# Placement of the second low score diagonal of each couple in the vector engine's statistics and normalise sequence

A Trainium2 kernel in raw Bass, reviewed for correctness before it was run.

## The reference

~~~python
import numpy as np
import jax
import jax.numpy as jnp
def _softmax(x, axis=-1):
    return jax.nn.softmax(x, axis=axis)
def _gelu(x):
    return jax.nn.gelu(x, approximate=True)
def _silu(x):
    return jax.nn.silu(x)
def _sigmoid(x):
    return jax.nn.sigmoid(x)
def _layernorm(x, axis=-1, eps=1e-05):
    m = jnp.mean(x, axis=axis, keepdims=True)
    v = jnp.var(x, axis=axis, keepdims=True)
    return (x - m) / jnp.sqrt(v + eps)
def _scatter_add(tgt, idx, src, axis=0):
    return tgt.at[idx].add(src)
def _segment_sum(src, seg, n):
    return jax.ops.segment_sum(src, seg, n)
kernel_name = 'mk_lm_tower_d1_tok_ids768_r4_1a2ed3'
def setup_inputs(seed: int=0):
    np.random.seed(seed)
    _w = jnp.asarray
    def _rec_inputs():
        import jax
        import jax.numpy as jnp
        _rk = jax.random.key(seed)
        x = jax.random.randint(jax.random.fold_in(_rk, 1), (16, 128), 0, 128, jnp.int32)
        mask_BS_i1_0 = jnp.where(jnp.ones((16, 128), dtype=bool), 1, 0).astype(jnp.int32)
        return (x, mask_BS_i1_0)
    x, mask_BS_i1_0 = _rec_inputs()
    def _L0_tok_setup():
        import jax, jax.numpy as jnp
        import numpy as np
        VOCAB = 8000
        D_MODEL = 192
        MAX_LEN = 128
        TYPE_VOCAB = 2
        PADDING_IDX = 1
        LN_EPS = 1e-12
        key = jax.random.key(seed)
        k1, k2, k3, k4, k5, k6 = jax.random.split(key, 6)
        B, S = (8, 1024)
        x = jax.random.randint(k1, (B, S), 0, MAX_LEN, dtype=jnp.int64)
        token_type_ids = jax.random.randint(k2, (B, S), 0, TYPE_VOCAB, dtype=jnp.int64)
        tok_table = jax.random.normal(k3, (VOCAB, D_MODEL), dtype=jnp.float32) * 0.02
        tok_table = tok_table.at[PADDING_IDX].set(0.0)
        pos_table = jax.random.normal(k4, (MAX_LEN, D_MODEL), dtype=jnp.float32) * 0.02
        type_table = jax.random.normal(k5, (TYPE_VOCAB, D_MODEL), dtype=jnp.float32) * 0.02
        gamma = jnp.ones((D_MODEL,), dtype=jnp.float32)
        beta = jnp.zeros((D_MODEL,), dtype=jnp.float32)
        return {'x': x, 'token_type_ids': token_type_ids, 'tok_table': tok_table, 'pos_table': pos_table, 'type_table': type_table, 'gamma': gamma, 'beta': beta}
    _L0_tok_all = _L0_tok_setup()
    _L0_tok_in = {k: v for k, v in _L0_tok_all.items() if k in ('tok_table', 'pos_table', 'type_table', 'gamma', 'beta')}
    del _L0_tok_all
    def _L0_attn_setup():
        import jax, jax.numpy as jnp
        import numpy as np
        import math
        B, L, DM = (4, 512, 192)
        H = 12
        FD = 16
        HD = DM // H
        EPS = 1e-12
        CHUNK = 128
        def taylor_exp(x):
            d = x.shape[-1]
            r2 = math.sqrt(2.0)
            rd = math.sqrt(float(d))
            rrd = math.sqrt(rd)
            x2 = (x[..., :, None] * x[..., None, :]).reshape(x.shape[:-1] + (d * d,)) / r2
            ones = jnp.ones(x.shape[:-1] + (1,), dtype=x.dtype)
            return jnp.concatenate([ones, x / rrd, x2 / rd], axis=-1)
        def linear_attn_causal(q, k, v, eps):
            b, h, l, D = q.shape
            e = v.shape[-1]
            n = l // CHUNK
            qc = q.reshape(b, h, n, CHUNK, D).transpose(2, 0, 1, 3, 4)
            kc = k.reshape(b, h, n, CHUNK, D).transpose(2, 0, 1, 3, 4)
            vc = v.reshape(b, h, n, CHUNK, e).transpose(2, 0, 1, 3, 4)
            mask = jnp.tril(jnp.ones((CHUNK, CHUNK), dtype=q.dtype))
            def step(carry, xs):
                S, s = carry
                qi, ki, vi = xs
                inner = jnp.einsum('bhcd,bhmd->bhcm', qi, ki) * mask
                num = jnp.einsum('bhcd,bhde->bhce', qi, S) + jnp.einsum('bhcm,bhme->bhce', inner, vi)
                den = jnp.einsum('bhcd,bhd->bhc', qi, s) + jnp.einsum('bhcd,bhcd->bhc', qi, jnp.cumsum(ki, axis=2))
                S = S + jnp.einsum('bhcd,bhce->bhde', ki, vi)
                s = s + ki.sum(axis=2)
                return ((S, s), num / (den + eps)[..., None])
            S0 = jnp.zeros((b, h, D, e), dtype=q.dtype)
            s0 = jnp.zeros((b, h, D), dtype=q.dtype)
            _, y = jax.lax.scan(step, (S0, s0), (qc, kc, vc))
            return y.transpose(1, 2, 0, 3, 4).reshape(b, h, l, e)
        key = jax.random.key(seed)
        k0, k1, k2, k3, k4 = jax.random.split(key, 5)
        hidden_states = jax.random.normal(k0, (B, L, DM), dtype=jnp.float32)
        scale = 1.0 / math.sqrt(DM)
        Wq = jax.random.normal(k1, (DM, H * FD), dtype=jnp.float32) * scale
        Wk = jax.random.normal(k2, (DM, H * FD), dtype=jnp.float32) * scale
        Wv = jax.random.normal(k3, (DM, H * HD), dtype=jnp.float32) * scale
        Wo = jax.random.normal(k4, (H * HD, DM), dtype=jnp.float32) * scale
        return {'hidden_states': hidden_states, 'Wq': Wq, 'Wk': Wk, 'Wv': Wv, 'Wo': Wo}
    _L0_attn_all = _L0_attn_setup()
    _L0_attn_in = {k: v for k, v in _L0_attn_all.items() if k in ('Wq', 'Wk', 'Wv', 'Wo')}
    del _L0_attn_all
    def _L0_ffn_setup():
        import jax, jax.numpy as jnp
        import numpy as np
        B, M, D = (32, 196, 192)
        N, P, H = (64, 1, 768)
        EPS = 1e-12
        def _l2norm(v, axis):
            n = jnp.sqrt(jnp.sum(v * v, axis=axis, keepdims=True))
            return v / jnp.maximum(n, EPS)
        key = jax.random.key(seed)
        ks = jax.random.split(key, 7)
        x = jax.random.normal(ks[0], (B, M, D), dtype=jnp.float32)
        phi = jax.random.normal(ks[1], (D, N, P), dtype=jnp.float32) * (1.0 / D ** 0.5)
        scale = jnp.ones((1,), dtype=jnp.float32)
        w1 = jax.random.normal(ks[2], (N, D, H), dtype=jnp.float32) * (1.0 / D ** 0.5)
        b1 = jnp.zeros((N, H), dtype=jnp.float32)
        w2 = jax.random.normal(ks[3], (N, H, D), dtype=jnp.float32) * (1.0 / H ** 0.5)
        b2 = jnp.zeros((N, D), dtype=jnp.float32)
        return {'x': x, 'phi': phi, 'scale': scale, 'w1': w1, 'b1': b1, 'w2': w2, 'b2': b2}
    _L0_ffn_all = _L0_ffn_setup()
    _L0_ffn_in = {k: v for k, v in _L0_ffn_all.items() if k in ('phi', 'scale', 'w1', 'b1', 'w2', 'b2')}
    del _L0_ffn_all
    return {'x': x, 'mask_BS_i1_0': mask_BS_i1_0, 'L0_tok_tok_table': _L0_tok_in['tok_table'], 'L0_tok_pos_table': _L0_tok_in['pos_table'], 'L0_tok_type_table': _L0_tok_in['type_table'], 'L0_tok_gamma': _L0_tok_in['gamma'], 'L0_tok_beta': _L0_tok_in['beta'], 'L0_attn_Wq': _L0_attn_in['Wq'], 'L0_attn_Wk': _L0_attn_in['Wk'], 'L0_attn_Wv': _L0_attn_in['Wv'], 'L0_attn_Wo': _L0_attn_in['Wo'], 'L0_ffn_phi': _L0_ffn_in['phi'], 'L0_ffn_scale': _L0_ffn_in['scale'], 'L0_ffn_w1': _L0_ffn_in['w1'], 'L0_ffn_b1': _L0_ffn_in['b1'], 'L0_ffn_w2': _L0_ffn_in['w2'], 'L0_ffn_b2': _L0_ffn_in['b2']}
def reference(x, mask_BS_i1_0, L0_tok_tok_table, L0_tok_pos_table, L0_tok_type_table, L0_tok_gamma, L0_tok_beta, L0_attn_Wq, L0_attn_Wk, L0_attn_Wv, L0_attn_Wo, L0_ffn_phi, L0_ffn_scale, L0_ffn_w1, L0_ffn_b1, L0_ffn_w2, L0_ffn_b2):
    import jax
    import jax.numpy as jnp
    def _L0_tok_ref(x, token_type_ids, tok_table, pos_table, type_table, gamma, beta):
        import jax, jax.numpy as jnp
        import numpy as np
        VOCAB = 8000
        D_MODEL = 192
        MAX_LEN = 128
        TYPE_VOCAB = 2
        PADDING_IDX = 1
        LN_EPS = 1e-12
        emb = tok_table[x] + pos_table[x] + type_table[token_type_ids]
        mean = jnp.mean(emb, axis=-1, keepdims=True)
        var = jnp.mean(jnp.square(emb - mean), axis=-1, keepdims=True)
        out = (emb - mean) * jax.lax.rsqrt(var + LN_EPS) * gamma + beta
        return out
    def _L0_attn_ref(hidden_states, Wq, Wk, Wv, Wo):
        import jax, jax.numpy as jnp
        import numpy as np
        import math
        B, L, DM = (4, 512, 192)
        H = 12
        FD = 16
        HD = DM // H
        EPS = 1e-12
        CHUNK = 128
        def taylor_exp(x):
            d = x.shape[-1]
            r2 = math.sqrt(2.0)
            rd = math.sqrt(float(d))
            rrd = math.sqrt(rd)
            x2 = (x[..., :, None] * x[..., None, :]).reshape(x.shape[:-1] + (d * d,)) / r2
            ones = jnp.ones(x.shape[:-1] + (1,), dtype=x.dtype)
            return jnp.concatenate([ones, x / rrd, x2 / rd], axis=-1)
        def linear_attn_causal(q, k, v, eps):
            b, h, l, D = q.shape
            e = v.shape[-1]
            n = l // CHUNK
            qc = q.reshape(b, h, n, CHUNK, D).transpose(2, 0, 1, 3, 4)
            kc = k.reshape(b, h, n, CHUNK, D).transpose(2, 0, 1, 3, 4)
            vc = v.reshape(b, h, n, CHUNK, e).transpose(2, 0, 1, 3, 4)
            mask = jnp.tril(jnp.ones((CHUNK, CHUNK), dtype=q.dtype))
            def step(carry, xs):
                S, s = carry
                qi, ki, vi = xs
                inner = jnp.einsum('bhcd,bhmd->bhcm', qi, ki) * mask
                num = jnp.einsum('bhcd,bhde->bhce', qi, S) + jnp.einsum('bhcm,bhme->bhce', inner, vi)
                den = jnp.einsum('bhcd,bhd->bhc', qi, s) + jnp.einsum('bhcd,bhcd->bhc', qi, jnp.cumsum(ki, axis=2))
                S = S + jnp.einsum('bhcd,bhce->bhde', ki, vi)
                s = s + ki.sum(axis=2)
                return ((S, s), num / (den + eps)[..., None])
            S0 = jnp.zeros((b, h, D, e), dtype=q.dtype)
            s0 = jnp.zeros((b, h, D), dtype=q.dtype)
            _, y = jax.lax.scan(step, (S0, s0), (qc, kc, vc))
            return y.transpose(1, 2, 0, 3, 4).reshape(b, h, l, e)
        b, l, _ = hidden_states.shape
        q = (hidden_states @ Wq).reshape(b, l, H, FD).transpose(0, 2, 1, 3)
        k = (hidden_states @ Wk).reshape(b, l, H, FD).transpose(0, 2, 1, 3)
        v = (hidden_states @ Wv).reshape(b, l, H, HD).transpose(0, 2, 1, 3)
        q = taylor_exp(q)
        k = taylor_exp(k)
        y = linear_attn_causal(q, k, v, EPS)
        y = y.transpose(0, 2, 1, 3).reshape(b, l, H * HD)
        return y @ Wo
    def _L0_ffn_ref(x, phi, scale, w1, b1, w2, b2):
        import jax, jax.numpy as jnp
        import numpy as np
        B, M, D = (32, 196, 192)
        N, P, H = (64, 1, 768)
        EPS = 1e-12
        def _l2norm(v, axis):
            n = jnp.sqrt(jnp.sum(v * v, axis=axis, keepdims=True))
            return v / jnp.maximum(n, EPS)
        xn = _l2norm(x, axis=2)
        phin = scale * _l2norm(phi, axis=0)
        logits = jnp.einsum('bmd,dnp->bmnp', xn, phin)
        d = jax.nn.softmax(logits, axis=1)
        b_, m_, n_, p_ = logits.shape
        c = jax.nn.softmax(logits.reshape(b_, m_, n_ * p_), axis=-1).reshape(b_, m_, n_, p_)
        xs = jnp.einsum('bmd,bmnp->bnpd', xn, d)
        h = jax.nn.gelu(jnp.einsum('bnpd,ndh->bnph', xs, w1) + b1[None, :, None, :], approximate=False)
        ys = jnp.einsum('bnph,nhd->bnpd', h, w2) + b2[None, :, None, :]
        y = jnp.einsum('bnpd,bmnp->bmd', ys, c)
        return y
    h = _L0_tok_ref(x, mask_BS_i1_0, L0_tok_tok_table, L0_tok_pos_table, L0_tok_type_table, L0_tok_gamma, L0_tok_beta)
    h = h + _L0_attn_ref(_layernorm(h, axis=-1), L0_attn_Wq, L0_attn_Wk, L0_attn_Wv, L0_attn_Wo)
    h = h + _L0_ffn_ref(_layernorm(h, axis=-1), L0_ffn_phi, L0_ffn_scale, L0_ffn_w1, L0_ffn_b1, L0_ffn_w2, L0_ffn_b2)
    return h
_drawn_inputs = setup_inputs
def setup_inputs(seed=0):
    import zlib
    import numpy as np
    out = dict(_drawn_inputs(seed))
    spreads = {'L0_tok_gamma': (1.0, 0.2),
     'L0_tok_beta': (0.0, 0.1),
     'L0_ffn_b1': (0.0, 0.8),
     'L0_ffn_b2': (0.0, 0.784)}
    factors = {'L0_ffn_phi': 8.0, 'L0_ffn_w1': 8.0, 'L0_ffn_w2': 8.0}
    for name, (base, spread) in spreads.items():
        noise = np.random.default_rng([zlib.crc32(name.encode()), seed]).standard_normal(out[name].shape)
        drawn = base * np.exp(spread * noise) if base else spread * noise
        out[name] = jnp.asarray(drawn.astype(out[name].dtype))
    for name, factor in factors.items():
        out[name] = (out[name] * factor).astype(out[name].dtype)
    return out
~~~

## The kernel before

This version passed the check below.

Parts that the change does not touch are left out, as marked.

~~~python
from contextlib import ExitStack
import concourse.bass as bass
from concourse import mybir
F32 = mybir.dt.float32
I32 = mybir.dt.int32
U32 = mybir.dt.uint32
ACT = mybir.ActivationFunctionType
ALU = mybir.AluOpType
AX = mybir.AxisListType
P = 128
B, S = 16, 128
D = 192
HD = D // 2
H, FD = 12, 16
HH = H // 2
NE, F = 64, 768
NC, J = 8, 2
NPAIR = NE // 2
G = 8
NG = NE // G
EARLY_NE = NE - 2 * G
GP = G // 2
KT1 = 2 * D // P
KT2 = F // P
SLOTS = 2 * GP
W1C = KT1 * F
W2C = 2 * KT2 * D
SLOT = W1C + W2C
LATE = 7620
TABLES = (8000, 128, 2)
MAGIC = float(0x5F3759DF)
PROJECT = ["XT'", "QK0'", "QK1'"]
ORDER = ["S0", "V", "S1", "PV0", "YT0", "XN~", "LT~", "PV1", "YN0", "XT'", "LN~", "WO0", "YT1", "QK0'", "DT~",
# ... lines 34 to 37 left out
def tower_kernel(nc, x, types, tok_table, pos_table, type_table, gamma, beta, wq, wk, wv, wo, phi, scale,
                 w1, b1, w2, b2, out):
    with ExitStack() as ctx:
        def sb(name, cols, parts=P):
            return ctx.enter_context(nc.sbuf_tensor(name, [parts, cols], F32))
        def sem(name):
            return ctx.enter_context(nc.semaphore(name))
# ... lines 45 to 49 left out
        b1_t = sb("b1_t", KT2 * NE)[:, :].rearrange("p (t n) -> p t n", t=KT2)
        odd = sb("odd", 1)[:, :].bitcast(I32)
        late = sb("late", LATE)
        def carve(tensor, at, sizes):
# ... lines 54 to 79 left out
        EARLY_SLOT = 6
# ... lines 81 to 110 left out
        psum = ctx.enter_context(nc.psum_tensor("psum", [P, 8, 512], F32))
        PV_BANK, Y_BANK, WO_BANK, SHARED_BANK = 3, 4, 5, 6
# ... lines 113 to 140 left out
        shared_free = [sem(f"shared_free{i}") for i in range(2)]
        diag_low = sem("diag_low")
        diag_high = sem("diag_high")
        scores_done = sem("scores_done")
# ... lines 145 to 186 left out
        y_dram = nc.dram_tensor("slot_outputs", [EARLY_NE * B, D], F32, kind="Internal").ap()
        weights_dram = nc.dram_tensor("last_combine_weights", [2 * G, B, S], F32, kind="Internal").ap()
        def order_of(c):
            return PROJECT if c is None else [s for s in ORDER if runs(s, c)]
        def shared(stage, c):
            uses, _ = shared_uses(order_of(c))
# ... lines 193 to 215 left out
        def runs(stage, c):
            if "'" in stage:
                return runs_next(c)
            return runs_prev(c) if "~" in stage else runs_self(c)
        def wait_free(eng, stage, c):
            bank, before = shared(stage, c)
            eng.wait_ge(shared_free[bank], before + 1)
        def diagonal(eng, c, j, g, ready):
            b = c * J + j
            if j == 0:
# ... lines 226 to 249 left out
        def _(sp):
            raw = ids.bitcast(I32)
            sp.dma_start(raw[0:B, 0:S], x).then_inc(ids_loaded, 16)
            sp.dma_start(raw[0:B, S:2 * S], types).then_inc(ids_loaded, 16)
# ... lines 254 to 288 left out
            def refill(i):
                for u in range(2):
# ... lines 291 to 298 left out
                    for half in range(2):
                        for slot in range(GP * u, GP * (u + 1)):
                            sp.wait_ge((w2_loaded[0] if half else w1_loaded)[slot], 16 * (i + 1))
                            load_w2(slot, w2_pairs[bass.ds(i * SLOTS + slot, 1)].squeeze(0), (half,))
            refill(1)
# ... lines 304 to 311 left out
        def _(pool):
# ... lines 313 to 333 left out
            def gather(k):
                rows, landed = (emb_second, gathered_second) if type(k) is int and k == 1 else (emb, gathered)
                if type(k) is not int or k > 1:
                    pool.wait_ge(emb_summed, 1 if type(k) is int and k == 2 else k)
                if type(k) is int:
                    index = id_all[:, :, k * J:(k + 1) * J]
                else:
                    index = id_couple
                    pool.tensor_copy(id_couple, id_all[:, :, bass.ds(k * J, J)]).then_inc(ids_staged, 1)
# ... lines 343 to 359 left out
            def body(c):
                if not runs_self(c):
                    return
                diagonal(pool, c, 1, 1, diag_high)
                if type(c) is not int or c < NC - 3:
                    gather(c + 3)
                if runs_embed(c):
                    scale_shift(c + 2)
                if runs_next(c):
                    diagonal(pool, c + 1, 0, 1, diag_high)
            gather(0)
            gather(1)
            scale_shift(0)
            gather(2)
            scale_shift(1)
            diagonal(pool, 0, 0, 1, diag_high)
            couples(pool, body, peeled=3)
            wait_free(pool, "XS~", NC)
# ... lines 378 to 385 left out
        def _(pe):
            pe.wait_ge(consts_ready, 7)
            def project(stage, c):
# ... lines 389 to 392 left out
                if stage == "XT'":
                    pe.wait_ge(xa_ready, 1 if c is None else c + 2)
                    for half in range(2):
                        for j in range(J):
                            mm = turn(pe, to[0:HD, (half * J + j) * S:(half * J + j + 1) * S],
                                      xa[:, j, half * HD:(half + 1) * HD], P)
                elif stage[:2] == "QK":
                    wait_free(pe, "XT'", c)
                    for half in range(2):
                        at = int(stage[2]) * D + half * HD
                        for k in range(2):
                            mm = pe.matmul(to[0:HD, half * J * S:(half + 1) * J * S], w_qkv[0:HD, k, at:at + HD],
                                           xa_t[0:HD, k, :], start=(k == 0), stop=(k == 1))
                else:
                    for j in range(J):
                        for k in range(2):
# ... lines 409 to 411 left out
            def scores(c, j):
# ... lines 413 to 415 left out
                for m, (bank, g, h0, n) in enumerate([(0, 0, 0, 4), (1, 0, 4, 2), (1, 1, 0, 2), (2, 1, 2, 4)]):
                    pe.wait_ge((diag_low, diag_high)[g], b + 1)
                    if not first(b) and m != 2:
                        pe.wait_ge(squared, 3 * b + (bank - 2))
# ... lines 420 to 458 left out
            def route(stage, c):
# ... lines 460 to 462 left out
                if stage == "XN~":
                    pe.wait_ge(xn_ready, c)
                    for half in range(2):
                        for j in range(J):
                            mm = turn(pe, to[0:HD, (half * J + j) * S:(half * J + j + 1) * S],
                                      xn[:, j, half * HD:(half + 1) * HD], P)
                elif stage == "LT~":
                    wait_free(pe, "XN~", c)
                    for j in range(J):
                        for k in range(2):
                            mm = pe.matmul(to[NE * j:NE * (j + 1), 0:S], phi_n2[0:HD, k, :],
                                           xn_t[0:HD, k, j * S:(j + 1) * S], start=(k == 0), stop=(k == 1),
                                           skip_group_check=True)
                elif stage == "LN~":
                    wait_free(pe, "LT~", c)
                    mm = turn(pe, to[:, 0:P], log_t, P)
                elif stage == "DT~":
                    pe.wait_ge(disp_ready, c)
                    mm = turn(pe, to[:, 0:P], disp, P)
                elif stage == "XS~":
                    wait_free(pe, "DT~", c)
                    for j in range(J):
                        even, oddn = disp_t[:, j, 0:NE:2], disp_t[:, j, 1:NE:2]
                        for rows, tile, lo, hi, rhs in ((slice(0, P), 0, 0, P, even), (slice(0, P), 1, D - P, D, oddn),
                                                        (slice(0, NE), 2, P, D, even), (slice(NE, P), 2, 0, D - P, oddn)):
                            at = (tile * J + j) * NPAIR
                            mm = pe.matmul(to[rows, at:at + NPAIR], xn[:, j, lo:hi], rhs,
                                           start=True, stop=True, skip_group_check=True)
                else:
                    pe.wait_ge(comb_ready, c)
                    for j in range(J):
                        mm = turn(pe, to[:, j * S:(j + 1) * S], comb[:, j].rearrange("p r n -> p (r n)"), P)
                mm.then_inc(shared_full[bank], 1)
            attend = {"S": scores, "PV": weigh, "YT": turn_y, "YN": turn_yn, "WO": project_out}
            def body(c):
                for stage in ORDER:
                    if not runs(stage, c):
                        continue
                    if "'" in stage or stage == "V":
                        project(stage, c)
                    elif "~" in stage:
                        route(stage, c)
                    else:
                        attend[stage[:-1]](c, int(stage[-1]))
            pe.wait_ge(ids_fixed, 1)
            for t in range(3):
                mm = turn(pe, psum[:, Y_BANK, t * B:(t + 1) * B], ids_f[0:B, t, :], B)
            mm.then_inc(ids_turned, 1)
            pe.wait_ge(phi_squared, 1)
            for c in range(2):
                mm = pe.matmul(psum[0:HD, WO_BANK, 0:NE], ones[0:HD, :], phi_sq[0:HD, c, :],
                               start=(c == 0), stop=(c == 1))
            mm.then_inc(phi_summed, 1)
            pe.wait_ge(b1_loaded, 16)
            for t in range(KT2):
                mm = turn(pe, psum[:, PV_BANK, t * NE:(t + 1) * NE], b1_sb[0:NE, t:F:KT2], NE)
            mm.then_inc(b1_turned, 1)
            pe.wait_ge(wqkv_loaded, 48)
            for stage in PROJECT:
                project(stage, None)
            pe.wait_ge(wo_loaded, 16)
            pe.wait_ge(phi_ready, 1)
            pe.wait_ge(b1_ready, 1)
            couples(pe, body)
            def combine_early():
                pe.wait_ge(b2_spread, 1)
                pe.wait_ge(y_loaded, 16)
                pe.wait_ge(weights_spread, 2)
                pe.wait_ge(y_ready, NG - 1)
                for c in range(NC):
                    if c >= 3:
                        pe.wait_ge(early_added, c - 2)
                    for j in range(J):
                        b = c * J + j
                        to = psum[:, 5 + c % 3, j * D:(j + 1) * D]
                        pe.matmul(to, combine_t[:, b, :], slot_out[:, b, :], start=True, stop=False)
                        mm = pe.matmul(to, spread_weights[0][:, b, :], y_sb[0], start=False, stop=True)
                    mm.then_inc(early_combined, 1)
            def group(i, u):
                g = 2 * i + u
                if is_group(i, u, NG - 1):
                    combine_early()
                if type(i) is not int:
                    pe.wait_ge(slots_staged, g - 1)
                elif g == 0:
                    wait_free(pe, "XS~", NC)
                for k in range(GP):
                    pe.wait_ge(w1_loaded[GP * u + k], 16 * (i + 1))
                for kt in range(KT1):
                    for half in range(2):
                        for k in range(GP):
                            columns = slots_t[:, kt, g * GP + k, :] if type(i) is int else staged[u][:, kt, k, :]
                            mm = pe.matmul(psum[32 * k:32 * k + 32, half, 0:F // 2], columns,
                                           w1_slot(GP * u + k)[:, kt, half * (F // 2):(half + 1) * (F // 2)],
                                           start=(kt == 0), stop=(kt == KT1 - 1), skip_group_check=True)
                mm.then_inc(w1_used, 1)
                pe.wait_ge(h_copied, 2 * g + 2)
                for t in range(KT2):
                    mm = turn(pe, psum[:, 2 + t // 4, (t % 4) * P:(t % 4 + 1) * P], h_sb[:, t, :], P)
                    if t in (3, KT2 - 1):
                        mm.then_inc(h_turned, 1)
                if u or not first(i):
                    pe.wait_ge(y_ready, g)
                for t in range(KT2):
                    if t in (0, KT2 // 2):
                        for k in range(GP):
                            pe.wait_ge(w2_loaded[t // (KT2 // 2)][GP * u + k], 16 * (i + 1))
                    if t in (0, 4):
                        pe.wait_ge(act_ready, 2 * g + (1 if t == 0 else 2))
                    for k in range(GP):
                        mm = pe.matmul(psum[32 * k:32 * k + 32, 4, 0:2 * D], act_t[:, t, 32 * k:32 * k + 32],
                                       w2_slot(GP * u + k)[:, :, t, :], start=(t == 0), stop=(t == KT2 - 1),
                                       skip_group_check=True)
                mm.then_inc(w2_used, 1)
            groups(pe, group)
            pe.wait_ge(y_ready, NG)
            pe.wait_ge(early_added, NC)
            for c in range(NC):
                for j in range(J):
                    mm = pe.matmul(psum[:, c, j * D:(j + 1) * D], spread_weights[1][:, c * J + j, :], y_sb[1],
                                   start=True, stop=True)
                mm.then_inc(combined, 1)
        @block.vector
        def _(dve):
            BEFORE, BODY = 81, 32
            base, done = [0], [0]
            def tick(ins):
                done[0] += 1
                ins.then_inc(vec_step, 1)
            def settle():
                dve.wait_ge(vec_step, base[0] + done[0])
            def step(ins):
                tick(ins)
                settle()
            def rsqrt(y, v, t, batch=None):
                tick(dve.tensor_scalar(y.bitcast(I32), v.bitcast(I32), 1, None, ALU.logical_shift_right))
                if batch is not None:
                    diagonal(dve, batch[0], batch[1] + 1, 0, diag_low)
                settle()
                step(dve.tensor_scalar(y.bitcast(I32), y.bitcast(I32), -1.0, MAGIC, ALU.mult, ALU.add))
                for k in range(3):
                    step(dve.scalar_tensor_tensor(out=t, in0=v, scalar=-0.5, in1=y, op0=ALU.mult, op1=ALU.mult))
                    tick(dve.tensor_tensor(t, t, y, ALU.mult))
                    if batch is not None:
                        mask_scores(batch[0], batch[1], k)
                    settle()
                    step(dve.scalar_tensor_tensor(out=y, in0=t, scalar=1.5, in1=y, op0=ALU.add, op1=ALU.mult))
            EMB, ATT, ROU = 0, J, 2 * J
            stats = small[:, 60:96].rearrange("p (j s) -> p j s", s=6)
            mv = small[:, 96:108].rearrange("p (j s) -> p j s", s=2)
            vs, rs, tmp = small[:, 108:116], small[:, 116:124], small[:, 124:132]
            max_d, den_d, rec_d = small[:, 132:133], small[:, 133:134], small[:, 134:135]
            max_c, den_c, rec_c = small[:, 136:138], small[:, 138:140], small[:, 140:142]
            den_y, rec_y = small[:, 142:154], small[:, 154:166]
            def statistics(e, a, r):
                def bn(at, rows):
                    for j in range(J):
                        ins = dve.bn_stats(stats[:, at + j, :], rows(j))
                    return ins
                def row(k):
                    return lambda j: hidden[:, bass.ds(k * J + j, 1), :]
                for k, done_rows in ((e, emb_normed), (a, xa_ready), (r, xn_ready)):
                    if k is not None and not first(k):
                        dve.wait_ge(done_rows, k)
                if e is not None:
                    if type(e) is int and e == 1:
                        rows3 = emb_second
                        dve.wait_ge(gathered_second, 16 * 3 * J)
                    else:
                        rows3 = emb
                        dve.wait_ge(gathered, 16 * 3 * J * (1 if first(e) else e))
                    tick(dve.tensor_tensor(emb_sum, rows3[:, 0], rows3[:, 1], ALU.add))
                if a is not None:
                    dve.wait_ge(hidden_ready, a + 1)
                    apart(dve)
                    ins = bn(ATT, row(a))
                if e is not None:
                    settle()
                    dve.tensor_tensor(emb_sum, emb_sum, rows3[:, 2], ALU.add).then_inc(emb_summed, 1)
                if r is not None:
                    dve.wait_ge(attended, J * (r + 1))
                    apart(dve)
                    ins = bn(ROU, row(r))
                if e is not None:
                    dve.wait_ge(emb_summed, e + 1)
                    apart(dve)
                    ins = bn(EMB, lambda j: emb_sum[:, j, :])
                step(ins)
                apart(dve)
                for at, k in ((ATT, a), (ROU, r), (EMB, e)):
                    if k is not None:
                        for j in range(J):
                            ins = dve.bn_aggr(mv[:, at + j, :], stats[:, at + j, :])
                step(ins)
                if e is not None:
                    tick(dve.tensor_scalar(vs[:, EMB:EMB + J], mv[:, EMB:EMB + J, 1], 1e-12, None, ALU.add))
                if a is not None:
                    tick(dve.tensor_scalar(vs[:, ATT:ATT + J], mv[:, ATT:ATT + J, 1], 1e-5, None, ALU.add))
                if r is not None:
                    tick(dve.tensor_scalar(vs[:, ROU:ROU + J], mv[:, ROU:ROU + J, 1], 1e-5, None, ALU.add))
                    tick(dve.tensor_scalar(vs[:, ROU + J:], mv[:, ROU:ROU + J, 1], float(D), None, ALU.mult))
                settle()
            def normalise(e, a, r, here=None):
                def centre(k, out, source, at, j):
                    return dve.tensor_scalar(out, source, mv[:, at + j, 0:1], rs[:, at + j:at + j + 1],
                                             ALU.subtract, ALU.mult)
                def attention_row(j):
                    if a is not None:
                        ins = centre(a, xa[:, j:j + 1, :], hidden[:, bass.ds(a * J + j, 1), :], ATT, j)
                        if j == J - 1:
                            ins.then_inc(xa_ready, 1)
                def embedded_row(j):
                    if e is not None:
                        ins = centre(e, hidden[:, bass.ds(e * J + j, 1), :], emb_sum[:, j:j + 1, :], EMB, j)
                        if j == J - 1:
                            ins.then_inc(emb_normed, 1)
                rsqrt(rs, vs, tmp, None if here is None else (here, 0))
                if r is None:
                    for row in (attention_row, embedded_row):
                        for j in range(J):
                            row(j)
                    return
                length, rstd_r, inverse = tmp[:, 0:J], rs[:, ROU:ROU + J], tmp[:, J:2 * J]
                tick(dve.tensor_tensor(length, vs[:, ROU + J:], rs[:, ROU + J:], ALU.mult))
                attention_row(0)
                settle()
                tick(dve.tensor_tensor(length, length, rstd_r, ALU.mult))
                attention_row(1)
                settle()
                tick(dve.tensor_scalar(length, length, 1e-12, None, ALU.max))
                embedded_row(0)
                settle()
                tick(dve.reciprocal(inverse, length))
                embedded_row(1)
                settle()
                step(dve.tensor_tensor(rstd_r, rstd_r, inverse, ALU.mult))
                for j in range(J):
                    ins = centre(r, xn[:, j:j + 1, :], hidden[:, bass.ds(r * J + j, 1), :], ROU, j)
                ins.then_inc(xn_ready, 1)
            def mask_scores(c, j, k):
                part = probs[:, j, 4 * k:4 * k + 4, :]
                dve.wait_ge(squared, 3 * (c * J + j) + (k + 1))
                dve.scalar_tensor_tensor(out=part, in0=part, scalar=1.0, in1=mask.unsqueeze(1).to_broadcast([P, 4, S]),
                                         op0=ALU.add, op1=ALU.mult).then_inc(masked, 1)
            heads = psum[:, Y_BANK, 0:3 * S].rearrange("p (h e) -> p h e", e=32)
            def invert_y(c, j):
                dve.wait_ge(y_turned, c * J + (j + 1))
                step(dve.tensor_scalar(den_y, heads[:, :, FD], 2e-12, None, ALU.add))
                tick(dve.reciprocal(rec_y, den_y))
            def normalise_y(c, j):
                settle()
                dve.tensor_tensor(yn.rearrange("p (h e) -> p h e", e=FD), heads[:, :, 0:FD],
                                  rec_y.unsqueeze(2).to_broadcast([P, H, FD]), ALU.mult).then_inc(y_normed, 1)
            def add_attention(c, j):
                b = c * J + j
                dve.wait_ge(wo_done, b + 1)
                row = hidden[:, bass.ds(b, 1), :]
                dve.tensor_tensor(row, row, psum[:, WO_BANK, 0:D].unsqueeze(1), ALU.add).then_inc(attended, 1)
            def dispatch_max(c):
                bank, before = shared("LT~", c)
                dve.wait_ge(shared_full[bank], before + 1)
                dve.tensor_reduce(max_d, psum[:, SHARED_BANK + bank, 0:S], AX.X, ALU.max, negate=True)\
                    .then_inc(max_d_ready, 1)
            def dispatch_norm(c):
                dve.wait_ge(exp_d_ready, c)
                step(dve.reciprocal(rec_d, den_d))
                dve.tensor_scalar(disp, exp_d, rec_d, None, ALU.mult).then_inc(disp_ready, 1)
            def combine_max(c):
                bank, before = shared("LN~", c)
                dve.wait_ge(shared_full[bank], before + 1)
                logits = psum[:, SHARED_BANK + bank, 0:P].rearrange("p (j n) -> p j n", j=J)
                step(dve.tensor_reduce(max_c, logits, AX.X, ALU.max))
                step(dve.tensor_tensor(log_c, logits, max_c.unsqueeze(2).to_broadcast([P, J, NE]), ALU.subtract))
                dve.sem_inc(shared_free[bank], 1)
                dve.sem_inc(log_c_ready, 1)
            def combine_norm(c):
                dve.wait_ge(exp_c_ready, c)
                step(dve.tensor_reduce(den_c, exp_c, AX.X, ALU.add))
                step(dve.reciprocal(rec_c, den_c))
                dve.tensor_tensor(comb, exp_c.unsqueeze(2).to_broadcast([P, J, 2, NE]),
                                  rec_c.unsqueeze(2).unsqueeze(3).to_broadcast([P, J, 2, NE]), ALU.mult)\
                    .then_inc(comb_ready, 1)
            def body(c):
                if type(c) is not int:
                    assert done[0] == BEFORE, done[0]
                    base[0], done[0] = c * BODY + (BEFORE - BODY), 0
                here, prev = runs_self(c), runs_prev(c)
                those = (c + 2 if runs_embed(c) else None, c + 1 if runs_next(c) else None, c - 1 if prev else None)
                if not runs_embed(c):
                    dve.wait_ge(emb_normed, NC)
                if not runs_next(c):
                    dve.wait_ge(xa_ready, NC)
                statistics(*those)
                if first(c):
                    diagonal(dve, 0, 0, 0, diag_low)
                normalise(*those, c if here else None)
                if here:
                    for k in range(3):
                        mask_scores(c, 1, k)
                    invert_y(c, 0)
                if prev:
                    dispatch_max(c)
                if here:
                    normalise_y(c, 0)
                if prev:
                    dispatch_norm(c)
                    combine_max(c)
                if here:
                    add_attention(c, 0)
                    invert_y(c, 1)
                    normalise_y(c, 1)
                if runs_next(c):
                    diagonal(dve, c + 1, 0, 0, diag_low)
                if prev:
                    combine_norm(c)
                if here:
                    add_attention(c, 1)
                if type(c) is not int:
                    assert done[0] == BODY, done[0]
                    base[0], done[0] = BEFORE + (NC - 3) * BODY, 0
            dve.memset(vs, 1.0).then_inc(vec_step, 1)
            done[0] += 1
            dve.wait_ge(ids_loaded, 32)
            raw = ids.bitcast(I32)
            step(dve.tensor_copy(ids_f[0:B, 0, :], raw[0:B, 0:S]))
            step(dve.tensor_copy(ids_f[0:B, 2, :], raw[0:B, S:2 * S]))
            step(dve.tensor_copy(ids_f[0:B, 1, :], ids_f[0:B, 0, :]))
            for t, n in enumerate(TABLES):
                f = ids_f[0:B, t, :]
                step(dve.tensor_scalar(ids_w[0:B, :], f, 0.0, float(n), ALU.is_lt, ALU.mult))
                step(dve.tensor_tensor(f, f, ids_w[0:B, :], ALU.add))
                step(dve.tensor_scalar(f, f, 0.0, float(n - 1), ALU.max, ALU.min))
            dve.sem_inc(ids_fixed, 1)
            dve.wait_ge(ids_turned, 1)
            dve.tensor_copy(small[:, 0:3 * B].bitcast(U32), psum[:, Y_BANK, 0:3 * B]).then_inc(ids_ready, 1)
            dve.wait_ge(consts_ready, 7)
            step(dve.tensor_scalar(odd, odd, 4, 1, ALU.logical_shift_right, ALU.bitwise_and))
            dve.wait_ge(phi_loaded, 32)
            dve.tensor_tensor(phi_sq[0:HD], phi_sb[0:HD], phi_sb[0:HD], ALU.mult).then_inc(phi_squared, 1)
            dve.wait_ge(phi_summed, 1)
            n2, r, t = (phi_w[0:HD, i * NE:(i + 1) * NE] for i in range(3))
            step(dve.tensor_copy(n2, psum[0:HD, WO_BANK, 0:NE]))
            rsqrt(r, n2, t)
            step(dve.tensor_tensor(t, n2, r, ALU.mult))
            step(dve.tensor_scalar(t, t, 1e-12, None, ALU.max))
            step(dve.reciprocal(r, t))
            step(dve.tensor_scalar(r, r, phi_w[0:HD, 3 * NE:3 * NE + 1], None, ALU.mult))
            dve.tensor_tensor(phi_n2[0:HD], phi_sb[0:HD], r.unsqueeze(1).to_broadcast([HD, 2, NE]), ALU.mult)\
                .then_inc(phi_ready, 1)
            dve.wait_ge(b1_turned, 1)
            dve.tensor_copy(b1_t, psum[:, PV_BANK, 0:KT2 * NE].rearrange("p (t n) -> p t n", t=KT2))\
                .then_inc(b1_ready, 1)
            statistics(0, None, None)
            normalise(0, None, None)
            statistics(1, 0, None)
            normalise(1, 0, None)
            couples(dve, body)
            def spread_last_weights():
                dve.wait_ge(weights_loaded, 16)
                step(dve.tensor_reduce(batch_of_row, ident.rearrange("p (e b) -> p b e", b=B), AX.X, ALU.add))
                for u in range(2):
                    dve.tensor_tensor(spread_weights[u], last_weights[:, u:u + 1, :].to_broadcast([P, B, S]),
                                      batch_of_row.unsqueeze(2).to_broadcast([P, B, S]), ALU.mult)\
                        .then_inc(weights_spread, 1)
            def add(c, bank, ready, done_adding):
                dve.wait_ge(ready, c + 1)
                rows = hidden[:, c * J:(c + 1) * J, :]
                dve.tensor_tensor(rows, rows, psum[:, bank, 0:J * D].rearrange("p (j d) -> p j d", j=J), ALU.add)\
                    .then_inc(done_adding, 1)
            def group(i, u):
                g = 2 * i + u
                if is_group(i, u, NG - 1):
                    for c in range(NC):
                        add(c, 5 + c % 3, early_combined, early_added)
                dve.wait_ge(w1_used, g + 1)
                dve.tensor_copy(h_sb[:, :, P // 2:P].rearrange("p t c -> p c t"),
                                psum[:, 1, 0:F // 2].rearrange("p (c t) -> p c t", t=KT2)).then_inc(h_copied, 1)
                for part, (t0, t1) in enumerate(((0, 4), (4, KT2))):
                    dve.wait_ge(h_turned, 2 * g + (part + 1))
                    dve.tensor_tensor(
                        h_t[:, t0:t1], psum[:, 2 + part, 0:(t1 - t0) * P].rearrange("p (t e b) -> p t e b", e=G, b=B),
                        b1_t[:, t0:t1, bass.ds(g * G, G)].unsqueeze(3).to_broadcast([P, t1 - t0, G, B]),
                        ALU.add).then_inc(bias_added, 1)
                if is_group(i, u, 0):
                    dve.wait_ge(ahead_loaded, 16)
                    dve.tensor_copy(w1_slot(0), ahead).then_inc(w1_loaded[0], 16)
                if is_group(i, u, NG - 2):
                    spread_last_weights()
                dve.wait_ge(y_low, g + 1)
                apart(dve)
                dve.copy_predicated(y_sb[u], odd.to_broadcast([P, D]), psum[:, 4, D:2 * D]).then_inc(y_ready, 1)
                if is_group(i, u, 1):
                    dve.wait_ge(b2_loaded, 16)
                    dve.wait_ge(w1_loaded[0], 32)
                    dve.tensor_copy(slot_out[NE:P], b2_rows.unsqueeze(1).to_broadcast([NE, B, D]))\
                        .then_inc(b2_spread, 1)
                    dve.memset(slot_out[NE // 2:NE], 0.0).then_inc(rows_zeroed, 1)
            groups(dve, group)
            dve.wait_ge(early_added, NC)
            for c in range(NC):
                add(c, c, combined, added)
        @block.scalar
        def _(act):
            def evacuate(stage, c):
                if c is not None and not runs(stage, c):
                    return
                bank, before = shared(stage, c)
                full = psum[:, SHARED_BANK + bank, :]
                act.wait_ge(shared_full[bank], before + 1)
                if stage == "XT'":
                    ins = act.copy(xa_t[0:HD], full[0:HD, :].rearrange("p (h m) -> p h m", h=2))
                elif stage[:2] == "QK":
                    n = int(stage[2])
                    act.copy((q_t, k_t)[n][0:HD], full[0:HD, :].rearrange("p (h m) -> p h m", h=2))\
                        .then_inc(qk_copied, 1)
                    act.wait_ge(qk_copied, n + 1 if c is None else 2 * (c + 1) + (n + 1))
                    act.sem_inc(shared_free[bank], 1)
                    return
                elif stage == "V":
                    ins = act.copy(v_aug[:, :, :, 0:FD], full[:, 0:J * D].rearrange("p (j h e) -> p j h e", j=J, e=FD))
                elif stage == "XN~":
                    ins = act.copy(xn_t[0:HD], full[0:HD, :].rearrange("p (h m) -> p h m", h=2))
                elif stage == "DT~":
                    ins = act.copy(disp_t, full[:, 0:P].rearrange("p (j n) -> p j n", j=J))
                elif stage == "XS~":
                    part = full[:, 0:3 * J * NPAIR].rearrange("p (t j n) -> p t n j", t=3, j=J)
                    even, oddn = bass.ds(c * J - J, J), bass.ds(c * J + (B - J), J)
                    act.copy(slots_t[:, 0, :, even], part[:, 0])
                    act.copy(slots_t[:, 2, :, oddn], part[:, 1])
                    act.copy(slots_t[0:NE, 1, :, even], part[0:NE, 2])
                    ins = act.copy(slots_t[NE:P, 1, :, oddn], part[NE:P, 2])
                else:
                    ins = act.copy(combine_t[:, bass.ds(c * J - J, J), :],
                                   full[:, 0:J * S].rearrange("p (j m) -> p j m", j=J))
# ... lines 897 to 923 left out
            def body(c):
                here = runs_self(c)
                if here:
                    square(c, 0)
                    evacuate("V", c)
# ... lines 929 to 933 left out
                dispatch_exp(c)
                if here:
                    copy_pv(c, 1)
                    copy_yn(c, 0)
# ... lines 938 to 941 left out
                evacuate("QK1'", c)
                if here:
                    copy_yn(c, 1)
                evacuate("XS~", c)
# ... lines 946 to 975 left out
_INS = ['x', 'mask_BS_i1_0', 'L0_tok_tok_table', 'L0_tok_pos_table', 'L0_tok_type_table', 'L0_tok_gamma',
        'L0_tok_beta', 'L0_attn_Wq', 'L0_attn_Wk', 'L0_attn_Wv', 'L0_attn_Wo', 'L0_ffn_phi', 'L0_ffn_scale',
        'L0_ffn_w1', 'L0_ffn_b1', 'L0_ffn_w2', 'L0_ffn_b2']
_OUT = ((16, 128, 192), 'float32')
def kernel(**inputs):
# ... lines 981 to 986 left out
    for name in _INS:
        a = _np.ascontiguousarray(inputs[name])
        arrays[f"in_{name}_dram"] = a
        args.append(nc.dram_tensor(f"in_{name}_dram", a.shape, _mybir.dt.from_np(a.dtype), kind="ExternalInput").ap())
    shape, dtype = _OUT
    args.append(nc.dram_tensor("out_0_dram", shape, _mybir.dt.from_np(_np.dtype(dtype)), kind="ExternalOutput").ap())
# ... lines 993 to 996 left out
~~~

## The change

Each couple of batches needs a block-diagonal operand on the vector engine for each batch's low heads. The build for batch `j = 1` moves out of the reciprocal-square-root helper and into `statistics`, right after the `bn_aggr` results settle. PE's second score pass can then find its operand ready slightly sooner. `rsqrt` becomes a plain chain of steps apart from the score masking it still hosts, and the number of `vec_step` ticks per couple stays the same.

~~~diff
--- before.py
+++ after.py
@@ -594,12 +594,9 @@
             def step(ins):
                 tick(ins)
                 settle()
             def rsqrt(y, v, t, batch=None):
-                tick(dve.tensor_scalar(y.bitcast(I32), v.bitcast(I32), 1, None, ALU.logical_shift_right))
-                if batch is not None:
-                    diagonal(dve, batch[0], batch[1] + 1, 0, diag_low)
-                settle()
+                step(dve.tensor_scalar(y.bitcast(I32), v.bitcast(I32), 1, None, ALU.logical_shift_right))
                 step(dve.tensor_scalar(y.bitcast(I32), y.bitcast(I32), -1.0, MAGIC, ALU.mult, ALU.add))
                 for k in range(3):
                     step(dve.scalar_tensor_tensor(out=t, in0=v, scalar=-0.5, in1=y, op0=ALU.mult, op1=ALU.mult))
                     tick(dve.tensor_tensor(t, t, y, ALU.mult))
@@ -613,9 +610,9 @@
             vs, rs, tmp = small[:, 108:116], small[:, 116:124], small[:, 124:132]
             max_d, den_d, rec_d = small[:, 132:133], small[:, 133:134], small[:, 134:135]
             max_c, den_c, rec_c = small[:, 136:138], small[:, 138:140], small[:, 140:142]
             den_y, rec_y = small[:, 142:154], small[:, 154:166]
-            def statistics(e, a, r):
+            def statistics(e, a, r, here=None):
                 def bn(at, rows):
                     for j in range(J):
                         ins = dve.bn_stats(stats[:, at + j, :], rows(j))
                     return ins
@@ -653,8 +650,10 @@
                     if k is not None:
                         for j in range(J):
                             ins = dve.bn_aggr(mv[:, at + j, :], stats[:, at + j, :])
                 step(ins)
+                if here is not None:
+                    diagonal(dve, here, 1, 0, diag_low)
                 if e is not None:
                     tick(dve.tensor_scalar(vs[:, EMB:EMB + J], mv[:, EMB:EMB + J, 1], 1e-12, None, ALU.add))
                 if a is not None:
                     tick(dve.tensor_scalar(vs[:, ATT:ATT + J], mv[:, ATT:ATT + J, 1], 1e-5, None, ALU.add))
@@ -751,9 +750,9 @@
                 if not runs_embed(c):
                     dve.wait_ge(emb_normed, NC)
                 if not runs_next(c):
                     dve.wait_ge(xa_ready, NC)
-                statistics(*those)
+                statistics(*those, c if here else None)
                 if first(c):
                     diagonal(dve, 0, 0, 0, diag_low)
                 normalise(*those, c if here else None)
                 if here:
~~~

## The check

The check is the build for the chip, then a run in the instruction-level simulator with its race detector on. The run must end, and the outputs must be finite and agree with the reference within bounds. The ways it can end:

A. it passes
B. a data race: two accesses to the same memory (SBUF, PSUM or DRAM) that nothing orders, a PSUM bank conflict among them
C. a semaphore race: a wait that different increments can meet, or an increment or clear that is not ordered with a wait and can change what the wait sees
D. deadlock or hang: instructions wait on each other for ever, whether the build finds the cycle, the simulator stops, or the run times out
E. NaN or inf turns up in an output or on the way
F. wrong values: finite, but they differ from the reference by more than the check allows
G. a read of memory that was never written or still holds another tile's data, or an access out of bounds
H. the build refuses the kernel: no space, an operand or instruction that the hardware rules do not allow, or a check of the builder such as low-precision accumulation
I. the chip stops the program with an error

## The review, before the run

The edit moves one call, `diagonal(dve, here, 1, 0, diag_low)`, from `rsqrt` to `statistics`. The arithmetic is untouched. What can break is order: DVE's program order, and the counts on `diag_low` and `scores_done`.

**vec_step counts.** The old shift was `tick`, diagonal, `settle`; the new one is `step`, which is still one tick. In both versions `diagonal` must signal through its `ready` argument and not tick, or `BEFORE, BODY = 81, 32` would not have held. The asserts therefore still hold. Safe.

**Operands of the moved neighbours.** `step(ins)` settles `mv` before the new call. The `vs` ticks come after it and end in `settle()`. `rsqrt` still settles after the shift. Safe.

**Other callers.** `statistics(0, None, None)` and `statistics(1, 0, None)` leave `here=None`. The phi call passes no batch to `rsqrt`. Neither builds a diagonal. Safe.

**Steady state, c >= 1.** Body c-1 issues `diagonal(dve, c + 1, 0, 0, diag_low)` near its end, in its own index, which builds batch 2c. Body c then builds batch 2c+1 from `statistics`. Only the `vs` instructions and one shift lie between the old and new places, and none of them signals another engine. PE's `scores(c, 0)` needs nothing that DVE issues in that gap. The order 2c, then 2c+1, is kept. Safe.

**Tail.** When `here` is false, `c if here else None` skips the call. Safe.

**First couple, c = 0.** This is the place that deserves the least trust. No earlier body has built batch 0, so it is built by `if first(c): diagonal(dve, 0, 0, 0, diag_low)`, which stands after `statistics(*those, c if here else None)`.

- Old order on DVE: `statistics`, diagonal b=0, then `normalise` → `rsqrt` → diagonal b=1.
- New order on DVE: `statistics` containing diagonal b=1, and only then diagonal b=0.

`runs_self(0)` is true, since Pool's peeled `body` also builds couple 0 and PE runs its scores. The swap therefore really happens.

PE's first use is `pe.wait_ge((diag_low, diag_high)[g], b + 1)`. For b=0 it needs `diag_low >= 1`.

The body of `diagonal` is not shown. The natural guard for a buffer shared by consecutive batches is a wait that the scores of batch b-1 are done, and `scores_done` is declared next to `diag_low` and `diag_high`. With one low buffer, building b=1 waits for `scores_done` to reach the count of batch 0.

That closes a cycle:
- DVE sits in diagonal b=1, waiting for the scores of b=0.
- PE sits in the scores of b=0, waiting for `diag_low >= 1`.
- The only instruction that could raise it for b=0 is diagonal b=0, which is later in DVE's in-order stream.

Pool's `diag_high` cannot help. ACT and the rest then stall behind PE.

In the old version diagonal b=1 also preceded every `mask_scores(0, 0, k)`, so no `squared` wait ordered its overwrite. That makes an explicit scores wait inside `diagonal` likely.

If there were instead one buffer per j, the swap would still fail. The branch `if j == 0:` probably holds the wait for `qk_copied`. Diagonal b=1 would then read `q_t` or `k_t` while ACT's copy is unordered with it. Its increment would also bring `diag_low` to 1 and release PE on a batch-0 operand not yet written. That would be a data race or an unwritten read.

**PSUM, shapes, numerics.** Banks, access patterns and dtypes are unchanged. Nothing new can be refused by the build.

No reading of `diagonal` consistent with the counts makes the swapped order sound. The question is only which symptom comes first, and tight SBUF plus the `scores_done` semaphore favour the single buffer and hence the hang.

Chances: A 3%, B 20%, C 2%, D 68%, E 1%, F 2%, G 3%, H 1%, I 0%.

Forecast: D.

## The result

The version deadlocked.

~~~text
DeadlockException: Deadlock detected!
simulate(): machine quiescent with 45 timeline(s) still parked — deadlock:
  core 0 I-1846: parked on SemWait { wait: SyncWait { sync_type: semaphore, id: 133, ant_name: Some("scores_done"), wait_mode: sem_ge_imm, wait_value: Some(2), wait_reg: None }, receive_overhead_ns: 7 }
  core 0 I-1847: parked on DeviceAcquire { device: Engine { engine: DVE, component: WAIT_STAGE }, role: OTHER, parts: DeviceParts { mask: 65535, mode: 0 } }
  core 0 I-1848: parked on DeviceAcquire { device: Engine { engine: DVE, component: WAIT_STAGE }, role: OTHER, parts: DeviceParts { mask: 65535, mode: 0 } }
  core 0 I-1850: parked on DeviceAcquire { device: Engine { engine: DVE, component: WAIT_STAGE }, role: OTHER, parts: DeviceParts { mask: 65535, mode: 0 } }
  core 0 I-2642: parked on SemWait { wait: SyncWait { sync_type: semaphore, id: 133, ant_name: Some("scores_done"), wait_mode: sem_ge_imm, wait_value: Some(1), wait_reg: None }, receive_overhead_ns: 8 }
  core 0 I-2644: parked on DeviceAcquire { device: Engine { engine: Activation, component: WAIT_STAGE }, role: OTHER, parts: DeviceParts { mask: 65535, mode: 0 } }
  core 0 I-2646: parked on DeviceAcquire { device: Engine { engine: Activation, component: WAIT_STAGE }, role: OTHER, parts: DeviceParts { mask: 65535, mode: 0 } }
  core 0 I-2648: parked on DeviceAcquire { device: Engine { engine: Activation, component: WAIT_STAGE }, role: OTHER, parts: DeviceParts { mask: 65535, mode: 0 } }
  core 0 I-2650: parked on DeviceAcquire { device: Engine { engine: Activation, component: WAIT_STAGE }, role: OTHER, parts: DeviceParts { mask: 65535, mode: 0 } }
  core 0 I-395: parked on SemWait { wait: SyncWait { sync_type: semaphore, id: 133, ant_name: Some("scores_done"), wait_mode: sem_ge_imm, wait_value: Some(4), wait_reg: None }, receive_overhead_ns: 35 }
  core 0 I-397: parked on DeviceAcquire { device: Engine { engine: Pool, component: WAIT_STAGE }, role: OTHER, parts: DeviceParts { mask: 65535, mode: 0 } }
  core 0 I-585: parked on DeviceAcquire { device: Engine { engine: PE, component: WAIT_STAGE }, role: OTHER, parts: DeviceParts { mask: 65535, mode: 0 } }
  core 0 I-585: parked on SemWait { wait: SyncWait { sync_type: semaphore, id: 131, ant_name: Some("diag_low"), wait_mode: sem_ge_imm, wait_value: Some(1), wait_reg: None }, receive_overhead_ns: 29 }
  core 0 I-587: parked on DeviceAcquire { device: Engine { engine: PE, component: WAIT_STAGE }, role: OTHER, parts: DeviceParts { mask: 65535, mode: 0 } }
[cut]
~~~

## The repair

A later version passed the same check. Against the failing version:

~~~diff
--- before.py
+++ after.py
@@ -589,35 +589,38 @@
             def tick(ins):
                 done[0] += 1
                 ins.then_inc(vec_step, 1)
             def settle():
                 dve.wait_ge(vec_step, base[0] + done[0])
             def step(ins):
                 tick(ins)
                 settle()
             def rsqrt(y, v, t, batch=None):
-                step(dve.tensor_scalar(y.bitcast(I32), v.bitcast(I32), 1, None, ALU.logical_shift_right))
+                tick(dve.tensor_scalar(y.bitcast(I32), v.bitcast(I32), 1, None, ALU.logical_shift_right))
+                if batch is not None:
+                    diagonal(dve, batch[0], batch[1] + 1, 0, diag_low)
+                settle()
                 step(dve.tensor_scalar(y.bitcast(I32), y.bitcast(I32), -1.0, MAGIC, ALU.mult, ALU.add))
                 for k in range(3):
                     step(dve.scalar_tensor_tensor(out=t, in0=v, scalar=-0.5, in1=y, op0=ALU.mult, op1=ALU.mult))
                     tick(dve.tensor_tensor(t, t, y, ALU.mult))
                     if batch is not None:
                         mask_scores(batch[0], batch[1], k)
                     settle()
                     step(dve.scalar_tensor_tensor(out=y, in0=t, scalar=1.5, in1=y, op0=ALU.add, op1=ALU.mult))
             EMB, ATT, ROU = 0, J, 2 * J
             stats = small[:, 60:96].rearrange("p (j s) -> p j s", s=6)
             mv = small[:, 96:108].rearrange("p (j s) -> p j s", s=2)
             vs, rs, tmp = small[:, 108:116], small[:, 116:124], small[:, 124:132]
             max_d, den_d, rec_d = small[:, 132:133], small[:, 133:134], small[:, 134:135]
             max_c, den_c, rec_c = small[:, 136:138], small[:, 138:140], small[:, 140:142]
             den_y, rec_y = small[:, 142:154], small[:, 154:166]
-            def statistics(e, a, r, here=None):
+            def statistics(e, a, r):
                 def bn(at, rows):
                     for j in range(J):
                         ins = dve.bn_stats(stats[:, at + j, :], rows(j))
                     return ins
                 def row(k):
                     return lambda j: hidden[:, bass.ds(k * J + j, 1), :]
                 for k, done_rows in ((e, emb_normed), (a, xa_ready), (r, xn_ready)):
                     if k is not None and not first(k):
                         dve.wait_ge(done_rows, k)
@@ -645,20 +648,18 @@
                     apart(dve)
                     ins = bn(EMB, lambda j: emb_sum[:, j, :])
                 step(ins)
                 apart(dve)
                 for at, k in ((ATT, a), (ROU, r), (EMB, e)):
                     if k is not None:
                         for j in range(J):
                             ins = dve.bn_aggr(mv[:, at + j, :], stats[:, at + j, :])
                 step(ins)
-                if here is not None:
-                    diagonal(dve, here, 1, 0, diag_low)
                 if e is not None:
                     tick(dve.tensor_scalar(vs[:, EMB:EMB + J], mv[:, EMB:EMB + J, 1], 1e-12, None, ALU.add))
                 if a is not None:
                     tick(dve.tensor_scalar(vs[:, ATT:ATT + J], mv[:, ATT:ATT + J, 1], 1e-5, None, ALU.add))
                 if r is not None:
                     tick(dve.tensor_scalar(vs[:, ROU:ROU + J], mv[:, ROU:ROU + J, 1], 1e-5, None, ALU.add))
                     tick(dve.tensor_scalar(vs[:, ROU + J:], mv[:, ROU:ROU + J, 1], float(D), None, ALU.mult))
                 settle()
             def normalise(e, a, r, here=None):
@@ -745,41 +746,41 @@
                 if type(c) is not int:
                     assert done[0] == BEFORE, done[0]
                     base[0], done[0] = c * BODY + (BEFORE - BODY), 0
                 here, prev = runs_self(c), runs_prev(c)
                 those = (c + 2 if runs_embed(c) else None, c + 1 if runs_next(c) else None, c - 1 if prev else None)
                 if not runs_embed(c):
                     dve.wait_ge(emb_normed, NC)
                 if not runs_next(c):
                     dve.wait_ge(xa_ready, NC)
-                statistics(*those, c if here else None)
+                statistics(*those)
                 if first(c):
                     diagonal(dve, 0, 0, 0, diag_low)
                 normalise(*those, c if here else None)
                 if here:
                     for k in range(3):
                         mask_scores(c, 1, k)
                     invert_y(c, 0)
                 if prev:
                     dispatch_max(c)
                 if here:
                     normalise_y(c, 0)
                 if prev:
                     dispatch_norm(c)
                     combine_max(c)
                 if here:
                     add_attention(c, 0)
                     invert_y(c, 1)
                     normalise_y(c, 1)
+                if prev:
+                    combine_norm(c)
                 if runs_next(c):
                     diagonal(dve, c + 1, 0, 0, diag_low)
-                if prev:
-                    combine_norm(c)
                 if here:
                     add_attention(c, 1)
                 if type(c) is not int:
                     assert done[0] == BODY, done[0]
                     base[0], done[0] = BEFORE + (NC - 3) * BODY, 0
             dve.memset(vs, 1.0).then_inc(vec_step, 1)
             done[0] += 1
             dve.wait_ge(ids_loaded, 32)
             raw = ids.bitcast(I32)
~~~

## Which parts matter

Each of these was run through the same check:

- the repair without its part at lines 614 to 614 (from `def statistics(e, a, r, here=None):`) of the failing version: passed the check
- the repair without its part at lines 773 to 776 (from `if runs_next(c):`) of the failing version: passed the check
- only the part of the repair at lines 598 to 598 (from `step(dve.tensor_scalar(y.bitcast(I32), v.bitcast(I32), 1, None, ALU.lo`) of the failing version: deadlocked, as before
- only the part of the repair at lines 654 to 655 (from `if here is not None:`) of the failing version: deadlocked, as before
- only the part of the repair at lines 754 to 754 (from `statistics(*those, c if here else None)`) of the failing version: deadlocked, as before
- only the part of the repair at lines 773 to 776 (from `if runs_next(c):`) of the failing version: deadlocked, as before

## Why

On DVE, couple 0 now builds its low diagonals in reverse.

- `statistics(*those, c if here else None)` comes first. Its `here` branch runs `diagonal(dve, here, 1, 0, diag_low)`, the build for batch 1.
- `if first(c): diagonal(dve, 0, 0, 0, diag_low)`, the build for batch 0, comes after it.

Before the change the batch 1 build sat in `rsqrt`, which `normalise` calls, so it came after batch 0's. Later couples are not affected in this way. Their batch `2c` build is issued near the end of the previous body by `diagonal(dve, c + 1, 0, 0, diag_low)`.

The cycle has two arms, each in code order.

- **DVE:** first the batch 1 build, with its wait on `scores_done`; later the batch 0 build, the one that should raise `diag_low` to 1.
- **PE:** first `pe.wait_ge((diag_low, diag_high)[g], b + 1)`, which asks for 1 at batch 0; then the score matmuls that must raise `scores_done`.

The message shows both arms. I-585 is parked on `diag_low` with `wait_value: Some(1)`, with PE instructions queued behind it. I-1846 is parked on `scores_done` with `wait_value: Some(2)`, and the next numbers wait for DVE's `WAIT_STAGE`. DVE therefore waits for score matmuls that PE cannot issue, and PE waits for a build further down DVE's in-order stream.

The other parked waits are consequences. One on `scores_done` at 1 stands just before parked Activation instructions. One at 4 stands just before a parked Pool instruction, where Pool's body reaches `diagonal(pool, c, 1, 1, diag_high)`.

The values 1, 2 and 4 fit one increment for each of the four score matmuls of a batch. The low half would be free after two and the high half after four. The increment and the body of `diagonal` are left out above, so that count is inferred.

The cure has two halves. The part at line 598 puts `diagonal(dve, batch[0], batch[1] + 1, 0, diag_low)` back between the shift's `tick` and `settle()`, after the batch 0 build. The parts at 654 and 754 stop the build in `statistics`. Together they restore the order 0, 1, so PE gets `diag_low` at 1 before DVE waits on `scores_done`. This removes the cycle and does not merely silence the check.

The runs of single parts agree.

- Line 598 alone deadlocked: the early build in `statistics` still stands ahead of batch 0's.
- Lines 654 to 655 alone, and line 754 alone, each deadlocked. Either one drops the only low build for batch 1. `diag_low` would then stay at 1 while PE needs 2. The next build, for couple 1, stands behind `mask_scores(c, 1, k)`, whose first wait is `squared` at 4. That is a different cycle, read from the code; those messages are not shown.
- The repair without line 614 passed. The unused parameter is harmless.
- The repair without lines 773 to 776 passed, and that part alone deadlocked. The exchange of `combine_norm` and the next couple's diagonal has nothing to do with the fault.

Line 598 with only one of 654 and 754 should also serve: not run. So should keeping the early build and moving the `first(c)` build ahead of `statistics`: not run.

## On a chip

A chip should hang as well, because both waits are ordinary semaphore waits in engine streams and every build in the code shown that raises `diag_low` stands at or behind the parked wait in DVE's stream. The Trainium skill, "Debugging Trainium Hangs", lists an unsatisfiable set of semaphore waits among the causes of a hang, which normally ends in an execution timeout. No run on a chip is shown.

## The review in hindsight

The review named the cause and the letter. The deciding step was to trace the first couple apart from the steady state: "New order on DVE: `statistics` containing diagonal b=1, and only then diagonal b=0". It then inferred a guard on `scores_done` in the unseen `diagonal`, from the neighbouring semaphore and from the lack of a `squared` wait before the old place. The message confirmed that guard.

Two statements went further than the evidence. The guard was described as waiting for "the count of batch 0". The value 2 on DVE against 4 beside the Pool instruction suggests instead a wait for one half of the batch's score matmuls. The appeal to "tight SBUF" rested on no count of bytes. Neither made the forecast wrong.

## What to carry to other kernels

When a call is moved across a function boundary in a software-pipelined kernel, list the issue order on that engine for the first trip separately, because a prologue may place its own first instance between the old and the new site. For each wait inside the moved call, find the instruction that must satisfy it and check that nothing this engine issues later stands on the path to it. An order that is sound in every later trip can still deadlock on the first.
